# A change to a kernel

A Trainium2 kernel in Tile for eight cores. Each change is traced through the code before it is run; then its result is given, and at the end why.

## The inputs

From the reference program:

~~~python
kernel_name = 'mk_xattn_ffn_d1_seqx_r4_429465'
~~~

The reference program's inputs, by name, type and shape, before any split over the cores:

~~~text
x: bfloat16 [32, 256, 256]
ctx_1024: bfloat16 [32, 256, 256]
L0_xattn_wq: bfloat16 [256, 256]
L0_xattn_bq: bfloat16 [256]
L0_xattn_wk: bfloat16 [256, 256]
L0_xattn_bk: bfloat16 [256]
L0_xattn_wv: bfloat16 [256, 256]
L0_xattn_bv: bfloat16 [256]
L0_xattn_wo: bfloat16 [256, 256]
L0_xattn_bo: bfloat16 [256]
L0_ffn_Wg: bfloat16 [8, 256]
L0_ffn_W1: bfloat16 [8, 512, 256]
L0_ffn_b1: bfloat16 [8, 512]
L0_ffn_A1: bfloat16 [8, 16, 256]
L0_ffn_B1: bfloat16 [8, 512, 16]
L0_ffn_W2: bfloat16 [8, 256, 512]
L0_ffn_b2: bfloat16 [8, 256]
L0_ffn_A2: bfloat16 [8, 16, 512]
L0_ffn_B2: bfloat16 [8, 256, 16]
L0_ffn_W3: bfloat16 [8, 512, 256]
L0_ffn_b3: bfloat16 [8, 512]
L0_ffn_A3: bfloat16 [8, 16, 256]
L0_ffn_B3: bfloat16 [8, 512, 16]
~~~

## The kernel

This version passes the check below. Parts that the changes do not touch are left out, as marked.

~~~python
import numpy as np
import concourse.bass as bass
import concourse.tile as tile
from concourse import mybir
from contextlib import ExitStack
BF = mybir.dt.bfloat16
FP = mybir.dt.float16
F32 = mybir.dt.float32
I32 = mybir.dt.int32
U32 = mybir.dt.uint32
ALU = mybir.AluOpType
ACTF = mybir.ActivationFunctionType
AX = mybir.AxisListType.X
G8 = ("core_a", "core_b", "hbm")
GROUPS = [list(range(8))]
SAFE_BOUND = 70.0
def input_shard_spec():
    spec = {"x": (G8, None, None), "ctx_1024": (G8, None, None)}
    for n in ("W1", "A1", "B1", "W2", "A2", "B2", "W3", "A3", "B3"):
        spec["L0_ffn_" + n] = (G8, None, None)
    for n in ("b1", "b3"):
# ... lines 22 to 40 stand in the diff
    xin, cin = ins["x"], ins["ctx_1024"]
    A = {k[len("L0_xattn_"):]: v for k, v in ins.items() if k.startswith("L0_xattn_")}
# ... lines 43 to 49 stand in the diff
        cp = es.enter_context(tc.sbuf_pool(name="const", bufs=1))
        wp = es.enter_context(tc.sbuf_pool(name="wall", bufs=1))
        ld_cm = tc.sbuf_pool(name="ld", bufs=1)
        ld = ld_cm.__enter__()
        wqT = cp.tile([128, 2, 16, 32], FP, name="wqT")
        wkT = cp.tile([128, 2, 16, 32], BF, name="wkT")
        va = cp.tile([128, NB, 2, 16, 17], BF, name="va")
        warm = ld.tile([128, 512], BF, name="warm")
        nc.vector.memset(warm[:], 0.0)
# ... lines 59 to 65 stand in the diff
        xr = xin.rearrange("b (i p) d -> p (b i) d", p=128)
        cr = cin.rearrange("b (i p) d -> p (b i) d", p=128)
        bqc = ld.tile([128, 2], BF, name="bqc")
        nc.sync.dma_start(out=x_sb[:, 0:4, :], in_=xr[:, 0:4, :])
        nc.scalar.dma_start(out=cst[:], in_=const_d[:, :])
        nc.gpsimd.dma_start(out=bqc[:], in_=A["bq"].rearrange("(c p) -> p c", p=128))
        nc.sync.dma_start(out=wn["wk"][:], in_=A["wk"].rearrange("(c p) d -> p c d", p=128))
# ... lines 73 to 77 left out
        bvc = cp.tile([128, 2], BF, name="bvc")
        nc.gpsimd.dma_start(out=bvc[:], in_=A["bv"].rearrange("(c p) -> p c", p=128))
        bor = cp.tile([1, 256], BF, name="bor")
        nc.gpsimd.dma_start(out=bor[:], in_=A["bo"].rearrange("(o d) -> o d", o=1))
        wgn = cp.tile([8, 256], BF, name="wgn")
        nc.gpsimd.dma_start(out=wgn[:], in_=M["Wg"][:, :])
        w1n = ld.tile([128, 4, 256], BF, name="w1n")
        w3n = ld.tile([128, 4, 256], BF, name="w3n")
        w2n = ld.tile([128, 2, 512], BF, name="w2n")
# ... lines 87 to 91 left out
        for k, n in (("B1", 4), ("B3", 4), ("B2", 2)):
            bn[k] = ld.tile([128, n, 16], BF, name="n_" + k)
            nc.sync.dma_start(out=bn[k][:], in_=M[k].rearrange("e (c p) r -> p (e c) r", p=128))
        an = {}
        for k in ("A1", "A3"):
            an[k] = ld.tile([16, 256], BF, name="n_" + k)
            nc.sync.dma_start(out=an[k][:], in_=M[k].rearrange("e r d -> (e r) d"))
        an["A2"] = ld.tile([16, 512], BF, name="n_A2")
        nc.sync.dma_start(out=an["A2"][:], in_=M["A2"].rearrange("e r h -> (e r) h"))
        bcol = {}
        for k in ("b1", "b3"):
            bcol[k] = ld.tile([128, 4], BF, name="n_" + k)
# ... lines 104 to 119 stand in the diff
        idh = cp.tile([128, 128], FP, name="idh")
        onesr = cp.tile([1, 128], BF, name="onesr")
        neghalf = cp.tile([128, 8], F32, name="neghalf")
        nc.gpsimd.memset(onesr[:], 1.0)
        nc.gpsimd.memset(neghalf[:], -0.5)
        nc.vector.tensor_copy(idh[:], idf)
        nc.vector.tensor_copy(idb[:], idf)
        wvT = cp.tile([128, 2, 256], BF, name="wvT")
        woT = cp.tile([128, 2, 256], BF, name="woT")
        wgT = cp.tile([128, 2, 8], FP, name="wgT")
        bop = cp.tile([128, 256], F32, name="bop")
        wall = wp.tile([128, 8, 3072], FP, name="wall")
        wmine = wp.tile([128, 3072], FP, name="wmine")
        qT = cp.tile([128, NB, 4, 256], FP, name="qT")
        kT = cp.tile([128, NB, 4, 256], FP, name="kT")
        xres = cp.tile([128, 8, 256], F32, name="xres")
        x2 = cp.tile([128, 8, 256], F32, name="x2")
# ... lines 137 to 144 stand in the diff
        nc.gpsimd.memset(onesb[:], 1.0)
        nc.vector.tensor_copy(triub[:], cst[:, 133:261])
        nc.vector.tensor_copy(trib[:], cst[0:8, 272:288])
        iota8 = cst[:, 264:272]
        def ln_stats(wk, src, nm):
            st = wk.tile([128, 2, 6], F32, name="st" + nm, tag="st")
            mv = wk.tile([128, 2, 2], F32, name="mv" + nm, tag="mv")
# ... lines 152 to 156 left out
            nc.gpsimd.tensor_scalar(rs[:], mv[:, :, 1], 1e-5, None, ALU.add)
            nc.gpsimd.tensor_tensor(rs[:], rs[:], neghalf[:, 0:2], ALU.pow)
            return mv, rs
        def ln_norm(src, dst, mv, rs):
            for i in range(2):
                nc.vector.tensor_scalar(dst[:, i, :], src[:, i, :], mv[:, i, 0:1], rs[:, i:i + 1], ALU.subtract, ALU.mult)
            nc.vector.memset(dst[:, :, 255:256], 1.0)
        safe = cp.tile([1, 1], I32, name="safe")
        with tc.psum_pool(name="p0", bufs=1) as pp, tc.sbuf_pool(name="s0", bufs=2) as wk, tc.manual_schedule():
            wps = pp.tile([128, 512], F32, name="wps", tag="nq", bufs=1)
            for _ in range(9):
                nc.tensor.matmul(wps[:], lhsT=warm[:, 0:128], rhs=warm[:], start=True, stop=True)
            wqf = ld.tile([128, 2, 256], FP, name="wqf")
            wql = cp.tile([128, 2], F32, name="wql")
            def wtrans(k, dst, src, dt, idn):
                t_ps = pp.tile([128, 2, 256], dt, name="t_ps", tag="t", bufs=2)
# ... lines 173 to 175 left out
                if k in ("wq", "wk"):
                    for dc in range(2):
                        o_ = dst[:, dc, :, 0:16]
                        i_ = t_ps[:, dc, :].rearrange("p (h r) -> p h r", r=16)
                        if k == "wk":
                            nc.scalar.copy(o_, i_)
                        else:
                            nc.vector.tensor_scalar(o_, i_, 0.25, None, ALU.mult)
                else:
                    nc.vector.tensor_copy(dst[:], t_ps[:])
            xv = [x_sb[:, 2 * b:2 * b + 2, :] for b in range(NB)]
# ... lines 187 to 189 left out
            def d_norm(b):
                xns[b] = wk.tile([128, 2, 256], FP, name="xn")
                ln_norm(xv[b], xns[b], *lns[b])
            def trans_c(b):
                cb = c_sb[:, 2 * b:2 * b + 2, :]
                cTs[b] = wk.tile([128, 2, 256], BF, name="cT")
                t2 = pp.tile([128, 2, 256], BF, name="t2", tag="t", bufs=2)
                for i in range(2):
                    for dc in range(2):
                        nc.tensor.transpose(t2[:, dc, i * 128:(i + 1) * 128], cb[:, i, dc * 128:(dc + 1) * 128], idb[:])
                nc.scalar.copy(cTs[b][:], t2[:])
            def trans_x(b):
                xnTs[b] = wk.tile([128, 2, 256], FP, name="xnT")
                t1 = pp.tile([128, 2, 256], FP, name="t1", tag="t", bufs=2)
                for i in range(2):
                    for dc in range(2):
                        nc.tensor.transpose(t1[:, dc, i * 128:(i + 1) * 128], xns[b][:, i, dc * 128:(dc + 1) * 128], idh[:])
                nc.vector.tensor_copy(xnTs[b][:], t1[:])
            def proj(b, w_, s_, d_):
                for gp in range(2):
                    pj = pp.tile([128, 2, 256], F32, name="pj", tag="pj", bufs=4)
                    for k in range(2):
                        g = gp * 2 + k
                        for dc in range(2):
                            nc.tensor.matmul(pj[:, k, :],
                                             lhsT=w_[:, dc, 4 * g:4 * g + 4, :].rearrange("p h r -> p (h r)"),
                                             rhs=s_[:, dc, :], start=(dc == 0), stop=(dc == 1))
                    if d_ is kT:
                        nc.scalar.activation(d_[:, b, 2 * gp:2 * gp + 2, :], pj[:], ACTF.Identity, bias=kaug)
                    else:
                        nc.scalar.copy(d_[:, b, 2 * gp:2 * gp + 2, :], pj[:])
            def proj_v(b):
                pv = pp.tile([128, 2, 256], F32, name="pv", tag="pj", bufs=4)
                for tt in range(2):
                    for dc in range(2):
                        nc.tensor.matmul(pv[:, tt, :], lhsT=cTs[b][:, dc, tt * 128:(tt + 1) * 128], rhs=wvT[:, dc, :],
                                         start=(dc == 0), stop=(dc == 1))
                nc.vector.tensor_copy(va[:, b, :, :, 0:16], pv[:].rearrange("p t (h r) -> p t h r", r=16))
            nsq = pp.tile([128, 2, NB, 2, 16], F32, name="nsq", tag="nq", bufs=1)
            sqs = {}
            def square(b, j):
                t = (qT, kT)[j]
                sqs[b, j] = wk.tile([128, 4, 256], BF, name="sq%d" % j, bufs=NB)
                (nc.gpsimd if j and b < 2 else nc.vector).tensor_tensor(sqs[b, j][:], t[:, b], t[:, b], ALU.mult)
# ... lines 234 to 258 left out
            def w_acc(wi, dc):
                wf, af, bt = bts[wi]
                acc = pp.tile([128, 512], F32, name="acc", tag="pj", bufs=4)
                nc.tensor.matmul(acc[:], lhsT=af[:, dc * 128:(dc + 1) * 128], rhs=bt[:], start=True, stop=False,
                                 skip_group_check=True)
# ... lines 264 to 274 left out
            def w2_acc(hp):
                bt2 = bts[2]
                acc = pp.tile([128, 512], F32, name="acc2", tag="pj", bufs=4)
                for k in range(2):
# ... lines 279 to 281 left out
                    for dc in range(2):
                        nc.tensor.matmul(acc[:, k * 256 + dc * 128:k * 256 + (dc + 1) * 128],
                                         lhsT=w2n[:, dc, hc * 128:(hc + 1) * 128], rhs=idb[:],
                                         start=False, stop=(k == 1 and dc == 1), skip_group_check=True)
                nc.scalar.copy(wmine[:, 2048 + hp * 512:2048 + (hp + 1) * 512], acc[:])
            def out_weights():
                wtrans("wo", woT, wn["wo"], BF, idb)
                bvr = wk.tile([128, 2, 128], BF, name="bvr", bufs=1)
                nc.vector.tensor_copy(bvr[:], bvc[:].unsqueeze(2).to_broadcast([128, 2, 128]))
                bo_ps = pp.tile([128, 256], F32, name="bo_ps", tag="nq2", bufs=1)
# ... lines 292 to 295 left out
                wgf = wk.tile([8, 256], FP, name="wgf", bufs=1)
                wgl = wk.tile([8, 1], F32, name="wgl", bufs=1)
                nc.vector.tensor_copy(wgl[:], wgn[:, 255:256])
                nc.vector.tensor_scalar(wgf[:], wgn[:], wgl[:, 0:1], None, ALU.subtract)
                g_ps = pp.tile([128, 2, 8], FP, name="g_ps", tag="t", bufs=2)
                for dc in range(2):
                    nc.tensor.transpose(g_ps[:, dc, :], wgf[:, dc * 128:(dc + 1) * 128], idh[0:8, 0:8])
# ... lines 303 to 305 left out
            for c in range(2):
                nc.vector.tensor_scalar(wqf[:, c, :], wn["wq"][:, c, :], wql[:, c:c + 1], None, ALU.subtract)
            nc.vector.tensor_copy(wqf[:, :, 255], bqc[:])
            wtrans("wk", wkT, wn["wk"], BF, idb)
# ... lines 310 to 312 left out
            wtrans("wq", wqT, wqf, FP, idh)
            wtrans("wv", wvT, wn["wv"], BF, idb)
            proj(0, wkT, cTs[0], kT)
            for b in range(NB):
                trans_x(b)
                if b + 1 < NB:
# ... lines 319 to 322 left out
                proj(b, wqT, xnTs[b], qT)
                if b + 2 < NB:
# ... lines 325 to 329 left out
                if b + 1 < NB:
                    proj(b + 1, wkT, cTs[b + 1], kT)
            for b in range(NB):
# ... lines 333 to 335 left out
            nc.vector.reduce_max(nm2[:], nsq[:].rearrange("p j b s h -> p j (b s h)"), axis=AX)
            nt_ = pp.tile([1, 2, 128], F32, name="nt_", tag="nq2", bufs=1)
# ... lines 338 to 340 left out
            nc.vector.reduce_max(nm1[:], nt_[:], axis=AX)
            bmx = wk.tile([1, 1], F32, name="bmx")
            nc.vector.tensor_tensor(bmx[:], nm1[:, 0:1], nm1[:, 1:2], ALU.mult)
            nc.vector.tensor_scalar(safe[:], bmx[:], SAFE_BOUND * SAFE_BOUND, None, ALU.is_le)
# ... lines 345 to 352 left out
            for hp in range(2):
                w2_acc(hp)
        ld_cm.__exit__(None, None, None)
        sv = nc.values_load(safe[0:1, 0:1], min_val=0, max_val=1)
        with tc.If(sv < 1, preferred_fallthrough_block=False):
            with tc.psum_pool(name="pm", bufs=2) as pp, tc.sbuf_pool(name="sm", bufs=2) as wk:
                for b in range(NB):
                    for sc in range(2):
                        m = wk.tile([128, 4, 4], F32, name="m")
                        for g in range(4):
                            s_ps = pp.tile([128, 4, 512], F32, name="ms", bufs=1)
                            for hh in range(4):
                                nc.tensor.matmul(s_ps[:, hh, 0:256],
                                                 lhsT=qT[32 * hh:32 * hh + 32, b, g, sc * 128:(sc + 1) * 128],
                                                 rhs=kT[32 * hh:32 * hh + 32, b, g, :], start=True, stop=True)
                            nc.vector.reduce_max(m[:, g, :], s_ps[:, :, 0:256], axis=AX)
                        mz = wk.tile([128, 4, 4, 32], FP, name="mz")
                        nc.vector.memset(mz[:], 0.0)
                        nc.vector.tensor_scalar(mz[:, :, :, 16], m[:], -1.0, None, ALU.mult)
                        mt = pp.tile([128, 4, 128], FP, name="mt")
                        for g in range(4):
                            nc.tensor.transpose(mt[:, g, :], mz[:, g, :, :].rearrange("p h r -> p (h r)"), idh[:])
                        q_ = qT[:, b, :, sc * 128:(sc + 1) * 128]
                        nc.vector.tensor_tensor(q_, q_, mt[:], ALU.add)
# ... lines 377 to 386 stand in the diff
        (wrecv,) = cc.sems
        winc = []
        out_r = out.rearrange("(r b) (i p) d -> b p r i d", r=8, p=128)
# ... lines 390 to 395 stand in the diff
            def at(u, f, *a):
                todo.setdefault(u, []).append((f, a))
            st_, gTs = {}, {}
            def p_tr(b):
                oT = wk.tile([128, 2, 256], FP, name="oT")
                t3 = pp.tile([128, 2, 256], FP, name="t3", tag="mm", bufs=2)
                for dc in range(2):
                    for i in range(2):
                        nc.tensor.transpose(t3[:, dc, i * 128:(i + 1) * 128], st_[b][:, i, dc * 128:(dc + 1) * 128], idh[:])
                nc.vector.tensor_copy(oT[:], t3[:])
                st_[b] = oT
            def p_out(b):
                oT = st_[b]
                po = pp.tile([128, 2, 256], F32, name="po", tag="mm", bufs=2)
                for sc in range(2):
                    for dc in range(2):
                        nc.tensor.matmul(po[:, sc, :], lhsT=oT[:, dc, sc * 128:(sc + 1) * 128], rhs=woT[:, dc, :],
                                         start=(dc == 0), stop=(dc == 1))
                x2b = x2[:, 2 * b:2 * b + 2, :]
                nc.vector.tensor_tensor(x2b, po[:], xres[:, 2 * b:2 * b + 2, :], ALU.add)
                zb = z[:, 2 * b:2 * b + 2, :]
                ln_norm(x2b, zb, *ln_stats(wk, x2b, "b"))
            def p_zt(b):
                zb = z[:, 2 * b:2 * b + 2, :]
                zT = wk.tile([128, 2, 256], FP, name="zT")
                t4 = pp.tile([128, 2, 256], FP, name="t4", tag="mm", bufs=2)
                for i in range(2):
                    for dc in range(2):
                        nc.tensor.transpose(t4[:, dc, i * 128:(i + 1) * 128], zb[:, i, dc * 128:(dc + 1) * 128], idh[:])
                nc.vector.tensor_copy(zT[:], t4[:])
                st_[b] = zT
            def p_lg(b):
                zT = st_[b]
                lg = pp.tile([128, 2, 8], F32, name="lg", tag="mm", bufs=2)
                for i in range(2):
                    for dc in range(2):
                        nc.tensor.matmul(lg[:, i, :], lhsT=zT[:, dc, i * 128:(i + 1) * 128], rhs=wgT[:, dc, :],
# ... lines 433 to 436 left out
                ix = wk.tile([128, 2, 8], U32, name="ix")
# ... lines 438 to 443 left out
                ohb = oh[:, 2 * b:2 * b + 2, :, :]
                nc.vector.tensor_tensor(ohb, iota8.unsqueeze(1).unsqueeze(1).to_broadcast([128, 2, 2, 8]),
                                        ixf[:].unsqueeze(3).to_broadcast([128, 2, 2, 8]), ALU.is_equal)
                nc.vector.tensor_tensor(mask[:, 2 * b:2 * b + 2, :], ohb[:, :, 0, :], ohb[:, :, 1, :], ALU.add)
                dd = wk.tile([128, 2], F32, name="dd")
                nc.vector.tensor_tensor(dd[:], mx[:, :, 0], mx[:, :, 1], ALU.subtract)
                st_[b] = dd
# ... lines 451 to 470 stand in the diff
                nc.vector.tensor_scalar(wb[:, :, 0], th[:], 0.5, 0.5, ALU.mult, ALU.add)
                nc.vector.tensor_scalar(wb[:, :, 1], th[:], -0.5, 0.5, ALU.mult, ALU.add)
                gp = wk.tile([128, 2, 2, 8], F32, name="gp")
                nc.gpsimd.tensor_tensor(gp[:], oh[:, 2 * b:2 * b + 2], wb.unsqueeze(3).to_broadcast([128, 2, 2, 8]), ALU.mult)
                nc.gpsimd.tensor_tensor(gates[:, 2 * b:2 * b + 2, :], gp[:, :, 0, :], gp[:, :, 1, :], ALU.add)
            def p_b2a(b):
                gT_ps = pp.tile([8, 256], F32, name="gT_ps", tag="mm", bufs=2)
                for i in range(2):
                    nc.tensor.transpose(gT_ps[:, i * 128:(i + 1) * 128], gates[:, 2 * b + i, :], idf)
                gTs[b] = wk.tile([8, 256], BF, name="gT")
                nc.vector.tensor_copy(gTs[b][:], gT_ps[:])
            def p_b2b(b):
                b_ps = pp.tile([128, 2, 256], F32, name="b_ps", tag="mm", bufs=2)
                for i in range(2):
                    nc.tensor.matmul(b_ps[:, i, :], lhsT=gTs[b][:, i * 128:(i + 1) * 128], rhs=b2n[:], start=True, stop=True)
# ... lines 486 to 579 stand in the diff
                for v in (u,):
                    b, hp = v // 8, v % 8
                    hq = hp // 4
                    if hp % 4 == 0:
                        o_ps[0] = pp.tile([128, 2, 8, 17], F32, name="o", tag="o", bufs=2)
                    pT = pTs.pop(v)
                    for j in range(2):
# ... lines 587 to 593 stand in the diff
                            st_[b] = wk.tile([128, 2, 256], FP, name="osb")
                        rc = wk.tile([128, 2, 8], F32, name="rc", tag="rc")
                        nc.vector.reciprocal(rc[:], o_ps[0][:, :, :, 16])
                        nc.vector.tensor_tensor(st_[b][:, :, hq * 128:(hq + 1) * 128].rearrange("p s (h r) -> p s h r", r=16),
                                                o_ps[0][:, :, :, 0:16],
# ... lines 599 to 683 stand in the diff
                    inc = cc.remote_dma_broadcast_einops(every[:], ob[:].rearrange("p i d -> p (i d)"), remote_sem=recv,
                                                         repeat="R p f -> S p R f")
# ... lines 686 to 703 stand in the diff
~~~

## The check

Each version is built for the chip and then run in the instruction-level simulator with its race detector on. The run must end, and the outputs must be finite and agree with the reference within bounds. A version can fail by a data race, a semaphore race, a deadlock, NaN or inf, wrong values, a read of memory that it has not written, or a refusal by the build. The simulator fills memory that was never written with NaN and refuses most reads of bytes that still belong to an earlier tile. Tile gives a tile its slot at its first write; tiles of one tag take their slots in the order in which the code first writes them, while other ready work may be reordered; a deadlock over slots is found when the kernel is built. The race detector takes semaphore waits and drains, with what follows from them, as order. Queue order serves between TensorE's matmuls and transposes, except in the row-tile case below; on another engine it does not order a compute instruction's write after an earlier compute instruction's read, whatever the distance. It also counts as data races, when nothing orders them, two engines on one PSUM bank and 32-partition quadrant, reads included; two matmuls from different row tiles of one tiling mode into one bank and quadrant; and two Pool instructions in which different Q7 cores both read or both write the same 16 partitions, the cores being counted from each operand's start partition. A wait on an engine's compute instruction covers its earlier compute instructions. Most reads of SBUF or PSUM bytes last written under another tensor's name are refused, padding included.

## Change 1, to the kernel above

~~~diff
--- before.py
+++ after.py
@@ -22,19 +22,19 @@
         spec["L0_ffn_" + n] = (G8, None)
     return spec
 def make_consts():
-    c = np.zeros((128, 440), np.float32)
+    c = np.zeros((128, 600), np.float32)
     c[:, 0:128] = np.eye(128)
     c[16::32, 128] = 1.0
     for h in range(4):
         c[32 * h:32 * h + 16, 129 + h] = 1.0
-        c[32 * h:32 * h + 32, 408 + h] = 1.0
     c[:, 133:261] = np.triu(np.ones((128, 128)), 1)
     c[:, 264:272] = np.arange(8)
     c[0:8, 272:280] = np.triu(np.ones((8, 8)), 1)
     c[0:8, 280:288] = np.triu(np.ones((8, 8)), 0)
-    c[:, 288:408] = np.repeat(np.arange(15), 8)
-    c[:, 416:424] = 512 * np.arange(8)
-    c[:, 424:439] = 128 * np.arange(15)
+    c[:, 288:320] = 64 * np.arange(32)
+    c[:, 320:328] = 128 * np.arange(8) + np.arange(128)[:, None]
+    c[:, 344:600] = np.repeat(np.arange(32), 8)
+    c[:, 328:336] = 768 * np.arange(8)
     return c
 def kernel(tc, ins, outs):
     nc = tc.nc
@@ -43,7 +43,8 @@
     M = {k[len("L0_ffn_"):]: v for k, v in ins.items() if k.startswith("L0_ffn_")}
     out = outs[0]
     NB = 4
-    NT = 15
+    NP = (16, 8)
+    QS = (range(0, 6), range(6, 8))
     const_d = nc.inline_tensor(make_consts(), name="const_c")
     es = ExitStack()
     with es:
@@ -59,7 +60,7 @@
         nc.vector.memset(wkT[:], 0.0)
         nc.vector.memset(wqT[:], 0.0)
         nc.vector.memset(va[:, :, :, :, 16:17], 1.0)
-        cst = cp.tile([128, 440], F32, name="cst")
+        cst = cp.tile([128, 600], F32, name="cst")
         x_sb = cp.tile([128, 8, 256], BF, name="x_sb")
         c_sb = ld.tile([128, 8, 256], BF, name="c_sb")
         wn = {k: ld.tile([128, 2, 256], BF, name="n_" + k) for k in ("wq", "wk", "wv", "wo")}
@@ -104,16 +105,15 @@
             nc.sync.dma_start(out=bcol[k][:], in_=M[k].rearrange("e (c p) -> p (e c)", p=128))
         b2n = cp.tile([8, 256], BF, name="b2n")
         nc.sync.dma_start(out=b2n[:], in_=M["b2"][:, :])
-        zd = [tc.dram_tile([4096, 256], FP, name="zd%d" % h) for h in range(2)]
-        yd = [tc.dram_tile([NT * 128, 256], BF, name="yd%d" % h) for h in range(2)]
+        zd = tc.dram_tile([6144, 256], FP, name="zd")
+        yd = tc.dram_tile([2048, 256], BF, name="yd")
         zero = cp.tile([128, 256], FP, name="zero")
         nc.vector.memset(zero[:], 0.0)
         for h in range(2):
-            nc.sync.dma_start(out=zd[h][:].rearrange("(t p) d -> p t d", p=128),
-                              in_=zero[:].unsqueeze(1).to_broadcast([128, 32, 256]))
+            nc.sync.dma_start(out=zd[h * 3072:(h + 1) * 3072, :].rearrange("(t p) d -> p t d", p=128),
+                              in_=zero[:].unsqueeze(1).to_broadcast([128, 24, 256]))
         idf = cst[:, 0:128]
         kaug = cst[:, 128:129]
-        hmask = cst[:, 408:412]
         blk = cp.tile([128, 4], BF, name="blk")
         nc.vector.tensor_copy(blk[:], cst[:, 129:133])
         idb = cp.tile([128, 128], BF, name="idb")
@@ -137,8 +137,10 @@
         z = cp.tile([128, 8, 256], FP, name="z")
         gates = cp.tile([128, 8, 8], F32, name="gates")
         wts = cp.tile([128, 8, 2], F32, name="wts")
-        pos = cp.tile([128, 8, 2], U32, name="pos")
-        posz = cp.tile([128, 8, 2], U32, name="posz")
+        pos = cp.tile([128, 6, 2], U32, name="pos")
+        posz = cp.tile([128, 6, 2], U32, name="posz")
+        posf = cp.tile([128, 2, 2], F32, name="posf")
+        iotaf = cp.tile([128, 1024], FP, name="iotaf")
         triub = cp.tile([128, 128], BF, name="triub")
         onesb = cp.tile([128, 128], BF, name="onesb")
         trib = cp.tile([8, 16], BF, name="trib")
@@ -377,10 +379,9 @@
         oh = cp.tile([128, 8, 2, 8], F32, name="oh")
         mask = cp.tile([128, 8, 8], BF, name="mask")
         rks = cp.tile([128, 8, 8], F32, name="rks")
-        trow = [cp.tile([1, NT], I32, name="trow%d" % h) for h in range(2)]
-        texp = [cp.tile([1, NT], I32, name="texp%d" % h) for h in range(2)]
-        ntot = [cp.tile([1, 1], I32, name="ntot%d" % h) for h in range(2)]
-        scat = [[], []]
+        trow = cp.tile([1, 32], I32, name="trow")
+        texp = [cp.tile([1, 2 * NP[h]], I32, name="texp%d" % h) for h in range(2)]
+        scat = []
         SYNC = mybir.DependencyInfo(mybir.DependencyClass.Sync, mybir.DependencyReason.DATA)
         cc_cm = tc.collective(replica_groups=GROUPS, shared_outs=[wall[:]], sems=1)
         cc = cc_cm.__enter__()
@@ -390,6 +391,9 @@
         with tc.psum_pool(name="apsum", bufs=1) as pp, tc.sbuf_pool(name="awork", bufs=2) as wk, tc.manual_schedule():
             todo = {}
             winc.append(cc.remote_dma_broadcast_einops(wall[:], wmine[:], remote_sem=wrecv, repeat="R p f -> S p R f"))
+            iot = wk.tile([128, 1024], I32, name="iot", bufs=1)
+            nc.gpsimd.iota(iot[:], pattern=[[1, 1024]], base=0, channel_multiplier=0)
+            nc.gpsimd.tensor_copy(iotaf[:], iot[:])
             for b in range(NB):
                 nc.gpsimd.tensor_tensor(xres[:, 2 * b:2 * b + 2, :], x_sb[:, 2 * b:2 * b + 2, :],
                                         bop[:].unsqueeze(1).to_broadcast([128, 2, 256]), ALU.add)
@@ -451,20 +455,21 @@
             def p_rank(b):
                 dd = st_[b]
                 rk = pp.tile([128, 2, 8], F32, name="rk", tag="mm", bufs=2)
-                q0 = (b // 2) * 4
+                q0 = QS[b // 3][0]
                 for i in range(2):
                     q = 2 * b + i
                     nc.tensor.matmul(rk[:, i, :], lhsT=triub[:], rhs=mask[:, q, :], start=True, stop=(q == q0))
                     for qq in range(q0, q):
                         nc.tensor.matmul(rk[:, i, :], lhsT=onesb[:], rhs=mask[:, qq, :], start=False, stop=(qq == q - 1))
                 nc.vector.tensor_copy(rks[:, 2 * b:2 * b + 2, :], rk[:])
-                rz = wk.tile([128, 2, 8], F32, name="rz")
-                nc.vector.tensor_tensor(rz[:], rk[:], cst[:, 416:424].unsqueeze(1).to_broadcast([128, 2, 8]), ALU.add)
-                pz = wk.tile([128, 2, 2, 8], F32, name="pz")
-                nc.vector.tensor_tensor(pz[:], oh[:, 2 * b:2 * b + 2], rz[:].unsqueeze(2).to_broadcast([128, 2, 2, 8]), ALU.mult)
-                pzf = wk.tile([128, 2, 2], F32, name="pzf")
-                nc.vector.reduce_sum(pzf[:], pz[:], axis=AX)
-                nc.vector.tensor_copy(posz[:, 2 * b:2 * b + 2, :], pzf[:])
+                if b < 3:
+                    rz = wk.tile([128, 2, 8], F32, name="rz")
+                    nc.vector.tensor_tensor(rz[:], rk[:], cst[:, 328:336].unsqueeze(1).to_broadcast([128, 2, 8]), ALU.add)
+                    pz = wk.tile([128, 2, 2, 8], F32, name="pz")
+                    nc.vector.tensor_tensor(pz[:], oh[:, 2 * b:2 * b + 2], rz[:].unsqueeze(2).to_broadcast([128, 2, 2, 8]), ALU.mult)
+                    pzf = wk.tile([128, 2, 2], F32, name="pzf")
+                    nc.vector.reduce_sum(pzf[:], pz[:], axis=AX)
+                    nc.vector.tensor_copy(posz[:, 2 * b:2 * b + 2, :], pzf[:])
                 th = wk.tile([128, 2], F32, name="th")
                 nc.scalar.activation(th[:], dd[:], ACTF.Tanh, scale=0.5)
                 wb = wts[:, 2 * b:2 * b + 2, :]
@@ -486,94 +491,123 @@
                 nc.vector.tensor_tensor(x2[:, 2 * b:2 * b + 2, :], x2[:, 2 * b:2 * b + 2, :], b_ps[:], ALU.add)
             def p_cnt(h):
                 cn = pp.tile([8, 1], F32, name="cn", tag="mm", bufs=2)
-                for q in range(4):
-                    nc.tensor.matmul(cn[:], lhsT=mask[:, 4 * h + q, :], rhs=onesb[:, 0:1], start=(q == 0), stop=(q == 3))
+                for q in QS[h]:
+                    nc.tensor.matmul(cn[:], lhsT=mask[:, q, :], rhs=onesb[:, 0:1], start=(q == QS[h][0]), stop=(q == QS[h][-1]))
                 ni = wk.tile([8, 1], I32, name="ni")
-                nc.vector.tensor_scalar(ni[:], cn[:], 127.0, None, ALU.add)
-                nc.vector.tensor_scalar(ni[:], ni[:], 7, None, ALU.logical_shift_right)
+                nc.vector.tensor_scalar(ni[:], cn[:], 63.0, None, ALU.add)
+                nc.vector.tensor_scalar(ni[:], ni[:], 6, None, ALU.logical_shift_right)
                 nb = wk.tile([8, 128], BF, name="nb")
                 nc.vector.tensor_copy(nb[:], ni[:].to_broadcast([8, 128]))
                 st_["n", h] = nb
             def p_pos(h):
                 nb = st_["n", h]
+                q0, nq, nt = QS[h][0], len(QS[h]), 2 * NP[h]
                 bs = pp.tile([128, 16], F32, name="bs", tag="mm", bufs=2)
                 nc.tensor.matmul(bs[:], lhsT=nb[:], rhs=trib[:], start=True, stop=True)
                 bse = wk.tile([128, 16], F32, name="bse")
                 nc.vector.tensor_copy(bse[:], bs[:])
-                rb = wk.tile([128, 4, 8], F32, name="rb")
-                nc.vector.scalar_tensor_tensor(rb[:], bse[:, 0:8].unsqueeze(1).to_broadcast([128, 4, 8]), 128.0,
-                                               rks[:, 4 * h:4 * h + 4, :], ALU.mult, ALU.add)
-                pr = wk.tile([128, 4, 2, 8], F32, name="pr")
-                nc.vector.tensor_tensor(pr[:], oh[:, 4 * h:4 * h + 4], rb[:].unsqueeze(2).to_broadcast([128, 4, 2, 8]), ALU.mult)
-                pf = wk.tile([128, 4, 2], F32, name="pf")
-                nc.vector.reduce_sum(pf[:], pr[:], axis=AX)
-                nc.vector.tensor_copy(pos[:, 4 * h:4 * h + 4, :], pf[:])
-                te = wk.tile([1, NT, 8], F32, name="te")
-                nc.vector.tensor_tensor(te[:], bse[0:1, 8:16].unsqueeze(1).to_broadcast([1, NT, 8]),
-                                        cst[0:1, 288:408].rearrange("p (t e) -> p t e", e=8), ALU.is_le)
-                tf = wk.tile([1, NT], F32, name="tf")
+                te = wk.tile([1, nt, 8], F32, name="te%d" % h, bufs=1)
+                nc.vector.tensor_tensor(te[:], bse[0:1, 8:16].unsqueeze(1).to_broadcast([1, nt, 8]),
+                                        cst[0:1, 344:344 + 8 * nt].rearrange("p (t e) -> p t e", e=8), ALU.is_le)
+                tf = wk.tile([1, nt], F32, name="tf%d" % h, bufs=1)
                 nc.vector.reduce_sum(tf[:], te[:], axis=AX)
                 nc.vector.tensor_scalar(tf[:], tf[:], 7.0, None, ALU.min)
                 nc.vector.tensor_copy(texp[h][:], tf[:])
-                nt8 = wk.tile([1, 8], F32, name="nt8")
-                nc.vector.tensor_tensor(nt8[:], bse[0:1, 8:16], bse[0:1, 0:8], ALU.subtract)
-                nc.vector.tensor_tensor(te[:], te[:], nt8[:].unsqueeze(1).to_broadcast([1, NT, 8]), ALU.mult)
-                tx = wk.tile([1, NT], F32, name="tx")
-                nc.vector.reduce_sum(tx[:], te[:], axis=AX)
-                nc.vector.scalar_tensor_tensor(tx[:], tx[:], -128.0, cst[0:1, 424:439], ALU.mult, ALU.add)
-                nc.vector.scalar_tensor_tensor(tx[:], tf[:], 512.0, tx[:], ALU.mult, ALU.add)
-                nc.vector.tensor_scalar(trow[h][:], tx[:], 3968.0, None, ALU.min)
-                nc.vector.tensor_copy(ntot[h][:], bse[0:1, 15:16])
-            def p_scat(h, q):
+                if h == 0:
+                    nt8 = wk.tile([1, 8], F32, name="nt8")
+                    nc.vector.tensor_tensor(nt8[:], bse[0:1, 8:16], bse[0:1, 0:8], ALU.subtract)
+                    nc.vector.tensor_tensor(te[:], te[:], nt8[:].unsqueeze(1).to_broadcast([1, nt, 8]), ALU.mult)
+                    tx = wk.tile([1, nt], F32, name="tx")
+                    nc.vector.reduce_sum(tx[:], te[:], axis=AX)
+                    nc.vector.scalar_tensor_tensor(tx[:], tx[:], -64.0, cst[0:1, 288:320], ALU.mult, ALU.add)
+                    nc.vector.scalar_tensor_tensor(tx[:], tf[:], 768.0, tx[:], ALU.mult, ALU.add)
+                    nc.vector.tensor_scalar(trow[:], tx[:], 6080.0, None, ALU.min)
+                rb = wk.tile([128, nq, 8], F32, name="rb%d" % h, bufs=1)
+                nc.vector.scalar_tensor_tensor(rb[:], bse[:, 0:8].unsqueeze(1).to_broadcast([128, nq, 8]), 64.0,
+                                               rks[:, q0:q0 + nq, :], ALU.mult, ALU.add)
+                pr = wk.tile([128, nq, 2, 8], F32, name="pr%d" % h, bufs=1)
+                nc.vector.tensor_tensor(pr[:], oh[:, q0:q0 + nq], rb[:].unsqueeze(2).to_broadcast([128, nq, 2, 8]), ALU.mult)
+                if h == 0:
+                    pf = wk.tile([128, 6, 2], F32, name="pf")
+                    nc.vector.reduce_sum(pf[:], pr[:], axis=AX)
+                    nc.vector.tensor_copy(pos[:], pf[:])
+                else:
+                    nc.vector.reduce_sum(posf[:], pr[:], axis=AX)
+            def p_scat(q):
                 for k in range(2):
                     ins_ = nc.gpsimd.indirect_dma_start(
-                        out=zd[h][:, :], out_offset=bass.IndirectOffsetOnAxis(ap=posz[:, 4 * h + q, k:k + 1], axis=0),
-                        in_=z[:, 4 * h + q, :], in_offset=None)
-                    key = "scatter%d" % h
+                        out=zd[:, :], out_offset=bass.IndirectOffsetOnAxis(ap=posz[:, q, k:k + 1], axis=0),
+                        in_=z[:, q, :], in_offset=None)
+                    key = "scatter"
                     tc.declare_no_dep(ins_.ins, group=key, reason="routed rows have slots of their own")
                     tc.add_to_no_dep_group(key, ins_.ins)
-                    scat[h].append(ins_.ins)
+                    scat.append(ins_.ins)
+            pg = cp.tile([128, 2, 1024], FP, name="pg")
+            pwT = cp.tile([128, 8, 256], FP, name="pwT")
+            def p_gat(i):
+                nc.vector.tensor_scalar(pg[:, i, :], iotaf[:], posf[:, i, 0:1], None, ALU.is_equal)
+                nc.vector.scalar_tensor_tensor(pg[:, i, :], iotaf[:], posf[:, i, 1:2], pg[:, i, :], ALU.is_equal, ALU.add)
+            def p_bca():
+                cb = wk.tile([128, 2, 2, 2, 128], FP, name="cb", bufs=1)
+                nc.vector.tensor_copy(cb[:, 0], posf[:].unsqueeze(3).to_broadcast([128, 2, 2, 128]))
+                nc.vector.tensor_copy(cb[:, 1], wts[:, 6:8, :].unsqueeze(3).to_broadcast([128, 2, 2, 128]))
+                st_["cb"] = cb
+            def p_bcb(j):
+                cb = st_["cb"]
+                bp = pp.tile([128, 2, 256], F32, name="bp", tag="mm", bufs=2)
+                for i in range(2):
+                    for k in range(2):
+                        nc.tensor.matmul(bp[:, k, i * 128:(i + 1) * 128], lhsT=cb[:, j, i, k, :], rhs=idh[:], start=True, stop=True)
+                bcs = wk.tile([128, 2, 256], FP, name="bcs%d" % j, bufs=1)
+                nc.scalar.copy(bcs[:], bp[:])
+                st_["bc", j] = bcs
+            def p_pw(p):
+                w2_ = wk.tile([128, 2, 256], FP, name="w2_")
+                nc.vector.scalar_tensor_tensor(w2_[:], st_["bc", 0][:], cst[:, 320 + p:321 + p], st_["bc", 1][:],
+                                               ALU.is_equal, ALU.mult)
+                nc.vector.tensor_tensor(pwT[:, p, :], w2_[:, 0, :], w2_[:, 1, :], ALU.add)
             for b in range(NB):
                 u0 = 8 * b + 8
-                d = (0, 1, 5, 6, 8, 9, 10, 12) if b < 3 else (0, 1, 2, 3, 4, 5, 6, 7)
+                d = (0, 1, 3, 4, 5, 6, 7, 8, 9) if b < 3 else (0, 1, 3, 4, 6, 7, 9, 8, 10)
                 at(u0 + d[0], p_tr, b)
                 at(u0 + d[1], p_out, b)
                 at(u0 + d[2], p_zt, b)
                 at(u0 + d[3], p_lg, b)
                 at(u0 + d[4], p_rank, b)
-                for i in range(2):
-                    at(u0 + d[4], p_scat, b // 2, 2 * (b % 2) + i)
-                if b % 2:
-                    at(u0 + d[5], p_cnt, b // 2)
-                    at(u0 + d[7], p_pos, b // 2)
-                at(u0 + d[6], p_b2a, b)
-                at(u0 + d[7], p_b2b, b)
+                if b < 3:
+                    for i in range(2):
+                        at(u0 + d[4], p_scat, 2 * b + i)
+                if b >= 2:
+                    at(u0 + d[5], p_cnt, b - 2)
+                    at(u0 + d[6], p_pos, b - 2)
+                at(u0 + d[7], p_b2a, b)
+                at(u0 + d[8], p_b2b, b)
+            uB = 8 * NB + 10
+            at(uB, p_gat, 0)
+            at(uB, p_bca)
+            at(uB + 1, p_gat, 1)
+            at(uB + 1, p_bcb, 0)
+            at(uB + 1, p_bcb, 1)
+            for p in range(8):
+                at(uB + 2 + p // 2, p_pw, p)
             NU = NB * 8
             osbs = {}
             o_ps = {}
             pTs = {}
-            qm = wk.tile([128, 2, 4, 4, 256], FP, name="qm", bufs=1)
-            def q_mask(b, j):
-                nc.vector.tensor_scalar(qm[:, b % 2, j], qT[:, b], hmask[:, j:j + 1], None, ALU.mult)
-            for j in range(4):
-                for b in range(1, NB):
-                    at(8 * b - 5 + j, q_mask, b, j)
             def scores(u):
                 if True:
                     b, hp = u // 8, u % 8
                     s_ps = pp.tile([128, 2, 2, 256], F32, name="s_ps", tag="s", bufs=2)
                     pT = wk.tile([128, 2, 2, 256], BF, name="pT", tag="pT", bufs=3)
                     pTs[u] = pT
-                    g, j0 = hp // 2, 2 * (hp % 2)
                     for tt in range(2):
-                        nc.tensor.matmul(s_ps[:, tt], lhsT=kT[:, b, g, tt * 128:(tt + 1) * 128],
-                                         rhs=qm[:, b % 2, j0:j0 + 2, g, :], start=True, stop=True)
+                        for j in range(2):
+                            h = hp * 2 + j
+                            g, hh = h // 4, h % 4
+                            nc.tensor.matmul(s_ps[:, j, tt, :], lhsT=kT[32 * hh:32 * hh + 32, b, g, tt * 128:(tt + 1) * 128],
+                                             rhs=qT[32 * hh:32 * hh + 32, b, g, :], start=True, stop=True)
                     nc.scalar.activation(pT[:], s_ps[:], ACTF.Exp)
-            q_mask(0, 0)
-            q_mask(0, 1)
             scores(0)
-            q_mask(0, 2)
-            q_mask(0, 3)
             for u in range(NU):
                 if u + 1 < NU:
                     scores(u + 1)
@@ -587,7 +621,7 @@
                         hl = (hp % 4) * 2 + j
                         for sc in range(2):
                             for tt in range(2):
-                                nc.tensor.matmul(o_ps[0][:, sc, hl, :], lhsT=pT[:, tt, j, sc * 128:(sc + 1) * 128],
+                                nc.tensor.matmul(o_ps[0][:, sc, hl, :], lhsT=pT[:, j, tt, sc * 128:(sc + 1) * 128],
                                                  rhs=va[:, b, tt, hq * 8 + hl, :], start=(tt == 0), stop=(tt == 1))
                     if hp % 4 == 3:
                         if hq == 0:
@@ -599,85 +633,118 @@
                                                 rc[:].unsqueeze(3).to_broadcast([128, 2, 8, 16]), ALU.mult)
                 for f, a in todo.get(u, ()):
                     f(*a)
-            def load_tiles(h):
-                zg = wk.tile([128, NT, 256], FP, name="zg%d" % h, bufs=1)
-                _, rv = nc.values_load_multi_w_load_instructions(
-                    trow[h][0:1, 0:NT], engines=[mybir.EngineType.SP], min_val=0, max_val=3968,
-                    skip_runtime_bounds_check_because="clamped to 3968 by the router")
-                for t in range(NT):
-                    ld = nc.sync.dma_start(out=zg[:, t, :], in_=zd[h][bass.ds(rv[t], 128), :])
-                    for s_ in scat[h]:
-                        tc.add_manual_dep(ld.ins, s_.name, SYNC, reason="rows of every scatter")
+            def load_tiles():
+                zg = wk.tile([128, 16, 256], FP, name="zg", bufs=1)
+                for c in range(0, 32, 8):
+                    _, rv = nc.values_load_multi_w_load_instructions(
+                        trow[0:1, c:c + 8], engines=[mybir.EngineType.SP], min_val=0, max_val=6080,
+                        skip_runtime_bounds_check_because="clamped to 6080 by the router")
+                    for t in range(c, c + 8):
+                        o_ = 64 * (t % 2)
+                        ld = nc.sync.dma_start(out=zg[o_:o_ + 64, t // 2, :], in_=zd[bass.ds(rv[t - c], 64), :])
+                        for s_ in scat:
+                            tc.add_manual_dep(ld.ins, s_.name, SYNC, reason="rows of every scatter")
                 return zg
-            def expert_tiles(h, zg, t0, t1, step):
-                zT, gs, gT = {}, {}, {}
-                _, ev = nc.values_load_multi_w_load_instructions(
-                    texp[h][0:1, t0:t1], engines=[mybir.EngineType.PE], min_val=0, max_val=7,
-                    skip_runtime_bounds_check_because="clamped to 7 by the router")
-                def s0(t):
-                    tz = pp.tile([128, 2, 128], FP, name="tz", tag="mm", bufs=2)
-                    for dc in range(2):
-                        nc.tensor.transpose(tz[:, dc, :], zg[:, t, dc * 128:(dc + 1) * 128], idh[:])
-                    zT[t] = wk.tile([128, 2, 128], FP, name="zTt", tag="zTt", bufs=3)
-                    nc.scalar.copy(zT[t][:], tz[:])
-                def s1(t):
-                    hh = pp.tile([128, 2, 512], F32, name="hh", tag="s", bufs=2)
+            def expert_pairs(h, step):
+                zT, gT, yT, yr = {}, {}, {}, {}
+                ev = {}
+                n = NP[h]
+                def regs(c):
+                    _, v = nc.values_load_multi_w_load_instructions(
+                        texp[h][0:1, 8 * c:8 * c + 8], engines=[mybir.EngineType.PE], min_val=0, max_val=7,
+                        skip_runtime_bounds_check_because="clamped to 7 by the router")
+                    for j in range(8):
+                        ev[8 * c + j] = v[j]
+                def w_(t, o):
+                    return wall[:, bass.ds(ev[t], 1), o:o + 128].rearrange("p o f -> p (o f)")
+                def s0(i):
+                    zT[i] = wk.tile([128, 2, 128], FP, name="zTt", tag="zTt", bufs=3)
+                    if h == 0:
+                        tz = pp.tile([128, 2, 128], FP, name="tz", tag="mm", bufs=2)
+                        for dc in range(2):
+                            nc.tensor.transpose(tz[:, dc, :], zgs[0][:, i, dc * 128:(dc + 1) * 128], idh[:])
+                    else:
+                        tz = pp.tile([128, 2, 128], F32, name="tzb", tag="mm", bufs=2)
+                        for dc in range(2):
+                            for q in range(2):
+                                nc.tensor.matmul(tz[:, dc, :], lhsT=z[:, 6 + q, dc * 128:(dc + 1) * 128],
+                                                 rhs=pg[:, q, i * 128:(i + 1) * 128], start=(q == 0), stop=(q == 1))
+                    nc.scalar.copy(zT[i][:], tz[:])
+                def s1(i):
+                    hh = pp.tile([128, 2, 4, 128], F32, name="hh", tag="s", bufs=2)
                     for wi in range(2):
+                        for k in range(2):
+                            for m in range(4):
+                                for dc in range(2):
+                                    nc.tensor.matmul(hh[:, wi, m, k * 64:(k + 1) * 64],
+                                                     lhsT=w_(2 * i + k, wi * 1024 + dc * 512 + m * 128),
+                                                     rhs=zT[i][:, dc, k * 64:(k + 1) * 64],
+                                                     start=(dc == 0), stop=(dc == 1))
+                    sl = wk.tile([128, 4, 128], BF, name="sl", tag="sl")
+                    nc.scalar.activation(sl[:], hh[:, 0], ACTF.Silu)
+                    gT[i] = wk.tile([128, 4, 128], FP, name="gTt", tag="gTt")
+                    nc.vector.tensor_tensor(gT[i][:], sl[:], hh[:, 1], ALU.mult)
+                def s2(i):
+                    y = pp.tile([128, 2, 128], F32, name="y", tag="mm" if h else "o", bufs=2)
+                    for k in range(2):
                         for dc in range(2):
-                            o_ = wi * 1024 + dc * 512
-                            nc.tensor.matmul(hh[:, wi, :], lhsT=zT[t][:, dc, :],
-                                             rhs=wall[:, bass.ds(ev[t - t0], 1), o_:o_ + 512].rearrange("p o f -> p (o f)"),
-                                             start=(dc == 0), stop=(dc == 1))
-                    sl = wk.tile([128, 512], BF, name="sl", tag="sl")
-                    nc.scalar.activation(sl[:], hh[:, 0, :], ACTF.Silu)
-                    gs[t] = wk.tile([128, 512], BF, name="gg", tag="gg")
-                    nc.vector.tensor_tensor(gs[t][:], sl[:], hh[:, 1, :], ALU.mult)
-                def s2(t):
-                    tg = pp.tile([128, 4, 128], BF, name="tg", tag="mm", bufs=2)
-                    for c in range(4):
-                        nc.tensor.transpose(tg[:, c, :], gs[t][:, c * 128:(c + 1) * 128], idb[:])
-                    gT[t] = wk.tile([128, 4, 128], BF, name="gTt", tag="gTt")
-                    nc.vector.tensor_copy(gT[t][:], tg[:])
-                def s3(t):
-                    y = pp.tile([128, 256], F32, name="y", tag="o", bufs=2)
-                    for c in range(4):
-                        o_ = 2048 + c * 256
-                        nc.tensor.matmul(y[:], lhsT=gT[t][:, c, :],
-                                         rhs=wall[:, bass.ds(ev[t - t0], 1), o_:o_ + 256].rearrange("p o f -> p (o f)"),
-                                         start=(c == 0), stop=(c == 3))
-                    yb = wk.tile([128, 256], BF, name="yb", tag="yb", bufs=3)
-                    nc.scalar.copy(yb[:], y[:])
-                    nc.sync.dma_start(out=yd[h][t * 128:(t + 1) * 128, :], in_=yb[:])
-                s0(t0)
-                if t0 + 1 < t1:
-                    s0(t0 + 1)
-                for i in range(t0, t1 + 2):
-                    if i < t1:
+                            for m in range(4):
+                                nc.tensor.matmul(y[:, dc, k * 64:(k + 1) * 64],
+                                                 lhsT=w_(2 * i + k, 2048 + m * 256 + dc * 128),
+                                                 rhs=gT[i][:, m, k * 64:(k + 1) * 64], start=(m == 0), stop=(m == 3))
+                    yT[i] = wk.tile([128, 2, 128], FP, name="yTt", tag="yTt")
+                    nc.vector.tensor_copy(yT[i][:], y[:])
+                def s3(i):
+                    ty = pp.tile([128, 256], FP, name="ty", tag="mm", bufs=2)
+                    for dc in range(2):
+                        nc.tensor.transpose(ty[:, dc * 128:(dc + 1) * 128], yT[i][:, dc, :], idh[:])
+                    yr[i] = wk.tile([128, 256], FP if h else BF, name="yb%d" % h, tag="yb%d" % h, bufs=3)
+                    nc.scalar.copy(yr[i][:], ty[:])
+                    if h == 0:
+                        nc.sync.dma_start(out=yd[i * 128:(i + 1) * 128, :], in_=yr[i][:])
+                def s4(i):
+                    if i == 0:
+                        st_["acc"] = pp.tile([128, 2, 256], F32, name="acc", tag="o", bufs=2)
+                    for q in range(2):
+                        nc.tensor.matmul(st_["acc"][:, q, :], lhsT=pwT[:, i, q * 128:(q + 1) * 128], rhs=yr[i][:],
+                                         start=(i == 0 and q == 0), stop=(i == n - 1), skip_group_check=True)
+                regs(0)
+                s0(0)
+                s0(1)
+                for i in range(0, n + 3):
+                    if i < n:
                         s1(i)
-                    if t0 <= i - 2:
+                    if i + 2 < n:
+                        s0(i + 2)
+                    if 0 <= i - 2 < n:
                         s3(i - 2)
-                    if i + 2 < t1:
-                        s0(i + 2)
-                    if t0 <= i - 1 < t1:
+                    if 0 <= i - 1 < n:
                         s2(i - 1)
-                    for f, a in todo.get(step + i - t0, ()):
+                    if h and 0 <= i - 3:
+                        s4(i - 3)
+                    if i % 4 == 2 and 2 * i + 4 < 2 * n:
+                        regs(i // 4 + 1)
+                    for f, a in todo.get(step + i, ()):
                         f(*a)
             ygs = {}
             def c_gather(b):
-                yg = wk.tile([128, 2, 2, 256], BF, name="yg", tag="yg", bufs=2)
+                yg = wk.tile([128, 2, 2, 256], BF, name="yg", tag="yg", bufs=3)
                 for i in range(2):
                     for k in range(2):
                         nc.gpsimd.indirect_dma_start(
-                            out=yg[:, i, k, :], out_offset=None, in_=yd[b // 2][:, :],
+                            out=yg[:, i, k, :], out_offset=None, in_=yd[:, :],
                             in_offset=bass.IndirectOffsetOnAxis(ap=pos[:, 2 * b + i, k:k + 1], axis=0))
                 ygs[b] = yg
             def c_out(b):
-                yg = ygs[b]
                 ob = wk.tile([128, 2, 256], BF, name="ob", tag="ob")
-                for i in range(2):
-                    q = 2 * b + i
-                    nc.vector.scalar_tensor_tensor(x2[:, q, :], yg[:, i, 0, :], wts[:, q, 0:1], x2[:, q, :], ALU.mult, ALU.add)
-                    nc.vector.scalar_tensor_tensor(ob[:, i, :], yg[:, i, 1, :], wts[:, q, 1:2], x2[:, q, :], ALU.mult, ALU.add)
+                if b == 3:
+                    nc.vector.tensor_tensor(ob[:], st_["acc"][:], x2[:, 6:8, :], ALU.add)
+                else:
+                    yg = ygs[b]
+                    for i in range(2):
+                        q = 2 * b + i
+                        nc.vector.scalar_tensor_tensor(x2[:, q, :], yg[:, i, 0, :], wts[:, q, 0:1], x2[:, q, :], ALU.mult, ALU.add)
+                        nc.vector.scalar_tensor_tensor(ob[:, i, :], yg[:, i, 1, :], wts[:, q, 1:2], x2[:, q, :], ALU.mult, ALU.add)
                 every = wk.tile([128, 8, 512], BF, name="every", tag="every", bufs=2)
                 with tc.collective(replica_groups=GROUPS, shared_outs=[every[:]], sems=1) as cc:
                     (recv,) = cc.sems
@@ -686,18 +753,16 @@
                     cc.wait_inc(recv, inc, acquire=[every[:]])
                 for i in range(2):
                     nc.sync.dma_start(out=out_r[b, :, :, i, :], in_=every[:, :, i * 256:(i + 1) * 256])
-            at(NU + 10, lambda: zgs.append(load_tiles(1)))
-            SB = NU + NT + 2
+            SB = NU + NP[0] + 3
             at(SB + 1, c_gather, 0)
-            at(SB + 3, c_gather, 1)
-            at(SB + 6, c_out, 0)
-            at(SB + 9, c_out, 1)
-            zgs = [load_tiles(0)]
+            at(SB + 1, c_gather, 1)
+            at(SB + 1, c_gather, 2)
+            at(SB + 5, c_out, 0)
+            at(SB + 7, c_out, 1)
+            at(SB + 10, c_out, 2)
+            zgs = [load_tiles()]
             cc.wait_inc(wrecv, winc[0], acquire=[wall[:]])
             cc_cm.__exit__(None, None, None)
-            expert_tiles(0, zgs[0], 0, NT, NU)
-            expert_tiles(1, zgs[1], 0, NT, SB)
-            for b in (2, 3):
-                c_gather(b)
-            for b in (2, 3):
-                c_out(b)
+            expert_pairs(0, NU)
+            expert_pairs(1, SB)
+            c_out(3)
~~~

### Trace

1. The diff, in order.
 - `make_consts`: `cst` widens from 440 to 600 columns. `hmask` goes, and step tables for 64-row tiles, 768-row strides and positions arrive.
 - `NP = (16, 8)` and `QS` split the tokens 6 blocks to 2.
 - One `zd` of 6144 rows and one `yd` of 2048 replace pairs. Zeroing takes two DMAs.
 - `pos` and `posz` shrink to 6 blocks; `posf` and `iotaf` are new.
 - `trow` is [1, 32], `texp` is [1, 32] and [1, 16], and `scat` is one list.
 - Pool gains `iota` and a copy.
 - `p_rank`, `p_cnt`, `p_pos` and `p_scat` use the new split. `p_gat`, `p_bca`, `p_bcb` and `p_pw` are added on tag "mm".
 - The `todo` times change. `qm` goes, and `scores` uses K=32 slices with `pT` as [j, tt].
 - `load_tiles` moves 32 tiles of 64 rows. `expert_pairs` puts weights on the stationary side (tags "s", "mm", "o").
 - `c_gather` has 3 buffers; `c_out(3)` reads `acc`.

2. Do the K=32 score matmuls collide? `s_ps` is [128, 2, 2, 256] F32, 4096 bytes and two banks; index j selects the bank. At u=0, j=0 is row tile 0 into bank 0 for both tt, and j=1 is row tile 32 into bank 1. At u=1, `h` is 2 and 3: row tiles 64 and 96, other slot. At u=31, h is 30 and 31, again 64 and 96 in separate banks. The PSUM page of the Trainium skill makes different row tiles of one tiling mode in one bank and quadrant at the same time an error, and here no live bank sees two. Slot reuse at u+2 passes through the Exp read, for which Tile makes the wait. `pT[:, j, tt, ...]` in the value product matches the new order. Heads stay separate because each has its own 32 rows of `qT` and `kT`. Closed.

3. Do the constants and capacities agree? Columns: 288:320 holds 32 steps of 64, 320:328 positions, 328:336 strides of 768, 344:600 exactly 256 entries. For nt=32 the slice ends at 344+256=600; for nt=16 at 472. Part 0 has 768 tokens, 1536 assignments, at most floor((1536+8*63)/64)=31 tiles of 32. Part 1 has 512 assignments, at most floor(1016/64)=15 of 16. The ranks are below 768, so `posz` stays below 6144. Everything fits.

4. Can `trow` leave the tensor? For a real tile it is 768e + 64(t - base), at most 5376+704=6080, and 64 rows end at 6144. For a spare tile e is clamped to 7, and t - total is at most 31-24=7, giving 5824. Rows without a scatter hold the zeros from two DMAs of 3072 rows, 24 blocks of 128 each. `zg` gets halves 0:64 and 64:128 of all 16 columns, so every byte of it is written. The loads carry Sync dependencies on all 12 scatters; these are in the list by u=29, before `load_tiles` is called after u=31.

5. Does the schedule run every step in order? For b=2, u0=24: rank and scatter at 29, count 30, `p_pos(0)` 31, then `p_b2a` 32 and `p_b2b` 33 inside the first expert loop. For b=3, u0=32: tr 32, out 33, zt 35, lg 36, rank 38, count 39, b2a 40, pos 41, b2b 42. uB=42: gat 42 and 43, `p_bca` 42, `p_bcb` 43, `p_pw` 44 to 47. Loop 0 covers 32 to 50, loop 1 51 to 61; `c_out(2)` lands at 51+10=61, the last trip. Nothing is dropped, and `posf`, `pg` and `pwT` are written before their reads.

6. Are the one-hot matrices right? `iotaf` in fp16 is exact to 1023. `p_gat` adds two distinct positions, and its second line rewrites the same bytes that it reads, at the same pattern. The broadcast `cb.T @ idh` gives token n's value in column n of every partition; `p_pw` compares with 128p+partition and multiplies by the weight. Positions are at most 1015, exact in fp16. Spare columns give zero in `tz` and finite rows against zero weights in `acc`.

7. Do the accumulation groups disturb each other? In `hh`, bank wi holds four m and two k regions; each region does dc=0 with start, then dc=1, before the next start clears the bits. Data are kept, since only bits are cleared. `y` does the same over m=0..3. In `acc`, one bank stays open: i=0, q=0 starts, and q=1 finds bits clear and overwrites; later trips add. Does another start fall in that bank? In part 1 `y` takes "mm" and only `acc` takes "o", and it has its slot alone. Closed.

8. PSUM space: "s" 2×2 banks, "o" 2, "mm" 2, eight in all; `bp`, `acc` and `hh` fit their slots.

9. Do rotating tiles deadlock? Trip i runs s1(i), s0(i+2), s3(i-2), s2(i-1), s4(i-3). `zTt` has 3 slots: s0(i+2) takes the slot of i-1, which s1 has read. `gTt` with 2: s1(i) needs gT[i-2], read by s2 in trip i-1. `yTt` with 2: s2(i-1) needs yT[i-3], read by s3 in trip i-1. `yb1` with 3 holds two live. Each "mm" tile is drained by the reads in its own step.

10. Are the expert registers present? `regs(0)`, then i=2, 6, 10 load chunks 1, 2, 3 for n=16; at i=14, 32<32 is false. For n=8 only i=2 loads. s1(4) needs ev[8], loaded at i=2. About 12 values are live at once against 15 before. `wall[:, e, wi*1024+dc*512+m*128]` has the contraction on partitions, and so has 2048+m*256+dc*128, so the products give hidden by token and d by token. A register-addressed stationary operand is new; the Trainium skill does not say it is disallowed.

11. Operands and gathers: `iota` and its copy on Pool start at partition 0, SBUF only; Tile orders the pair. `gT` has one PSUM input. All new transposes keep fp16 on both sides. `yd` gets 16×128=2048 rows before the gathers at 52. `c_out(3)` reads `acc` after s4(7) at i=10. Space: `qm` frees 16384 bytes and the staging about 7 KiB, against about 23 KiB added, so growth is small.

12. No fault was found. The riskiest new access is the row-tiled score write, closed by j selecting the bank in `s_ps[:, j, tt, :]`; the dynamic stationary operand is the residual doubt at build. The forecast is a pass.

Verdict before the run: it passes the check (chance of passing: 80 in 100).

### Result

The version passed the check.

## Why change 1 passed

A near version read memory that it had not written, or went out of bounds:

~~~text
concourse.bass_interp.WorkerFailure: Worker process crashed during simulation: 1 (exit code 1), 2 (exit code 1), 3 (exit code 1), 4 (exit code 1), 5 (exit code 1), 6 (exit code 1), 7 (exit code 1), 8 (exit code 1)
Worker 1 raised RuntimeError: Attempt to read data for sbuf tensor trow_974 (id: 130) accessed memory that's uninitialized
(The other workers' errors are in this exception's `raised`, and on stderr.)
~~~

From that version to this one:

~~~diff
--- before.py
+++ after.py
@@ -569,5 +569,5 @@
             for b in range(NB):
                 u0 = 8 * b + 8
-                d = (0, 1, 4, 5, 6, 7, 8, 9) if b < 3 else (0, 1, 3, 4, 6, 7, 8, 9)
+                d = (0, 1, 3, 4, 5, 6, 7, 8, 9) if b < 3 else (0, 1, 3, 4, 6, 7, 9, 8, 10)
                 at(u0 + d[0], p_tr, b)
                 at(u0 + d[1], p_out, b)
@@ -580,7 +580,7 @@
                 if b >= 2:
                     at(u0 + d[5], p_cnt, b - 2)
-                    at(u0 + d[7], p_pos, b - 2)
-                at(u0 + d[6], p_b2a, b)
-                at(u0 + d[7], p_b2b, b)
+                    at(u0 + d[6], p_pos, b - 2)
+                at(u0 + d[7], p_b2a, b)
+                at(u0 + d[8], p_b2b, b)
             uB = 8 * NB + 10
             at(uB, p_gat, 0)
~~~

The code's rule is that `trow` must be written before its register loads are traced. `load_tiles()` runs when the `u` loop ends, so its last chance is trip 31. It reads `trow[0:1, c:c + 8]`, and `p_pos(0)` is the only writer.

In this version b=2 has u0=24. `p_rank` runs at 29, `p_cnt` at 30 and `at(u0 + d[6], p_pos, b - 2)` with d[6]=7 gives 31, the last trip of the attention loop. Only `p_b2a` (32) and `p_b2b` (33) slip into the expert loop, and nothing before the loads needs them.

The near version had d[7]=9 for `p_pos`, so it ran at 24+9=33, inside `expert_pairs(0, NU)`. `load_tiles()` had already read `trow`, which matches "sbuf tensor trow_974 ... accessed memory that's uninitialized". `regs(0)` would likewise have read `texp[0]` early (likely, since the run stopped on `trow` first).

The kernel before the change was protected because part 0 ended with b=1: u0=16, d[7]=12, `p_pos(0)` at 28.

The trace in hindsight. The forecast was right. Step 5 decided it: "`p_pos(0)` 31", together with step 4's "before `load_tiles` is called after u=31". Neither step named the write of `trow` before its read; step 5 closes only `posf`, `pg` and `pwT`.

Step 2 is false at the end: "At u=31, h is 30 and 31". There hp=7, so h is 14 and 15; h % 4 is 2 and 3, and row tiles 64 and 96 stand. Step 1 is false where it puts `p_gat`, `p_bca`, `p_bcb` and `p_pw` on tag "mm": only `p_bcb` takes a PSUM tile (`bp`), and the other three write SBUF.

The result settles step 10's doubt about the register-addressed stationary operand for the build and simulator only; on the chip it is not run.

To carry over. When deferred steps are rescheduled by trip number, compute the trip of each writer whose result is read at a fixed point between loops, here `trow` at `load_tiles()`, and check that it falls before that point.
